# A change to a kernel

A Trainium2 kernel in raw Bass. Each change is traced through the code before it is run; then its result is given, and at the end why.

## The inputs

From the reference program:

~~~python
kernel_name = 'mk_conv_preact_d1_conv_nchw128_225164'
_drawn_inputs = setup_inputs
def setup_inputs(seed: int = 0):
    np.random.seed(seed)
    _w = jnp.asarray
    def _rec_inputs():
        import jax
        import jax.numpy as jnp
        _gk = jax.random.key(seed)
        x = -0.0002091 + 1 * jax.random.normal(jax.random.fold_in(_gk, 1), (64, 128, 56, 56), jnp.float32)
        return x
    x = _rec_inputs()
    def _L0_conv_setup():
        import jax, jax.numpy as jnp
        import numpy as np
        BN_EPS = 1e-05
        def binary_activation(x):
            out_fwd = jnp.sign(x)
            m1 = (x < -1.0).astype(x.dtype)
            m2 = (x < 0.0).astype(x.dtype)
            m3 = (x < 1.0).astype(x.dtype)
            out1 = -1.0 * m1 + (x * x + 2.0 * x) * (1.0 - m1)
            out2 = out1 * m2 + (-x * x + 2.0 * x) * (1.0 - m2)
            out3 = out2 * m3 + 1.0 * (1.0 - m3)
            return jax.lax.stop_gradient(out_fwd - out3) + out3
        def binary_conv3x3(x, w, stride=1):
            scale = jax.lax.stop_gradient(jnp.mean(jnp.abs(w), axis=(1, 2, 3), keepdims=True))
            bw_no_grad = jax.lax.stop_gradient(scale * jnp.sign(w))
            cw = jnp.clip(w, -1.0, 1.0)
            bw = bw_no_grad - jax.lax.stop_gradient(cw) + cw
            return jax.lax.conv_general_dilated(x, bw, window_strides=(stride, stride), padding=[(1, 1), (1, 1)], dimension_numbers=('NCHW', 'OIHW', 'NCHW'))
        def batchnorm_inference(y, gamma, beta, mean, var):
            inv = gamma * jax.lax.rsqrt(var + BN_EPS)
            return y * inv[None, :, None, None] + (beta - mean * inv)[None, :, None, None]
        key = jax.random.key(seed)
        k1, k2, k3 = jax.random.split(key, 3)
        N, Cin, Cout, H, W = (64, 128, 128, 56, 56)
        x = jax.random.normal(k1, (N, Cin, H, W), dtype=jnp.float32)
        weight = jax.random.normal(k2, (Cout, Cin, 3, 3), dtype=jnp.float32) * 0.1
        gamma = jnp.ones((Cout,), dtype=jnp.float32)
        beta = jnp.zeros((Cout,), dtype=jnp.float32)
        bn_mean = jnp.zeros((Cout,), dtype=jnp.float32)
        bn_var = jax.random.uniform(k3, (Cout,), dtype=jnp.float32)
        return {'x': x, 'weight': weight, 'gamma': gamma, 'beta': beta, 'bn_mean': bn_mean, 'bn_var': bn_var}
    _L0_conv_all = _L0_conv_setup()
    _L0_conv_in = {k: v for k, v in _L0_conv_all.items() if k in ('weight', 'gamma', 'beta', 'bn_mean', 'bn_var', )}
    del _L0_conv_all
    return {
        "x": x,
        "L0_conv_weight": _L0_conv_in["weight"],
        "L0_conv_gamma": _L0_conv_in["gamma"],
        "L0_conv_beta": _L0_conv_in["beta"],
        "L0_conv_bn_mean": _L0_conv_in["bn_mean"],
        "L0_conv_bn_var": _L0_conv_in["bn_var"],
    }
def setup_inputs(seed=0):
    import zlib
    import numpy as np
    out = dict(_drawn_inputs(seed))
    spreads = {'L0_conv_gamma': (1.0, 0.2), 'L0_conv_beta': (0.0, 0.513), 'L0_conv_bn_mean': (0.0, 0.328)}
    factors = {}
    for name, (base, spread) in spreads.items():
        noise = np.random.default_rng([zlib.crc32(name.encode()), seed]).standard_normal(out[name].shape)
        drawn = base * np.exp(spread * noise) if base else spread * noise
        out[name] = jnp.asarray(drawn.astype(out[name].dtype))
    for name, factor in factors.items():
        out[name] = (out[name] * factor).astype(out[name].dtype)
    return out
~~~

## The kernel

This version passes the check below.

~~~python
from contextlib import ExitStack
import concourse.bass as bass
from concourse import mybir
F32 = mybir.dt.float32
F32R = mybir.dt.float32r
BF16 = mybir.dt.bfloat16
FP16 = mybir.dt.float16
FP8 = mybir.dt.float8e4
ALU = mybir.AluOpType
ACT = mybir.ActivationFunctionType
AX_X = mybir.AxisListType.X
GN_EPS = 1e-5
BN_EPS = 1e-5
GROUPS = 32
B = 3072.0
def gn_binary_conv_kernel(nc: bass.Bass, x: bass.AP, weight: bass.AP, gamma: bass.AP, beta: bass.AP,
                          bn_mean: bass.AP, bn_var: bass.AP, out: bass.AP):
    N, C, H, W = x.shape
    O, _, KH, KW = weight.shape
    assert C == 128 and O == 128 and KH == 3 and KW == 3 and H % 8 == 0 and N % 2 == 0
    CG = C // GROUPS
    HW = H * W
    TAPS = KH * KW
    TERMS = C * TAPS
    assert 2 * TERMS < B and TERMS * (B + 1) < 2 ** 24
    UNIT = 2.0 ** -20
    TICK = 2.0 ** -24
    assert TERMS < 2048 and B * UNIT / TICK < 65504
    P = N // 2
    NB = 6
    ROWS = 8
    CHUNK = ROWS * W
    CHUNKS = H // ROWS
    GR = [(0, 4), (4, 7)]
    G = len(GR)
    PKR = [(0, 28), (28, 56)]
    PKN = len(PKR)
    PIECE = 448
    DPIECES = HW // PIECE
    TUP = 2 * DPIECES
    JP = 2
    JN = HW // JP
    WP = W + 2
    TURNS = 4
    assert CHUNKS == 7 and CHUNK <= 512 and DPIECES * PIECE == HW and JP * JN == HW
    x_v = x.rearrange("n c h w -> n c (h w)")
    out_v = out.rearrange("n c h w -> n c (h w)")
    w_v = weight.rearrange("o c kh kw -> o (c kh kw)")
    taps = [(ky, kx) for ky in range(KH) for kx in range(KW)]
    def there(n):
        return 0 <= n < P
    with ExitStack() as ctx:
        def sb(name, shape, dt=F32):
            return ctx.enter_context(nc.sbuf_tensor(name, shape, dt))
        def psum(name, shape, dt=F32):
            return ctx.enter_context(nc.psum_tensor(name, shape, dt))
        def sem(name):
            return ctx.enter_context(nc.semaphore(name))
        xt = [sb(f"xt{i}", [C, 2, HW]) for i in range(NB)]
        s = sb("s", [C, 2, H, W], FP8)
        pk = [sb(f"pk{i}", [C, H + 2, WP], F32R) for i in range(2)]
        bot = sb("bot", [O, HW], FP16)
        junk = sb("junk", [C, HW], FP8)
        tuples = [sb(f"tuples{i}", [C, TUP, 3]) for i in range(2)]
        chan = [sb(f"chan{i}", [C, 2, 3]) for i in range(2)]
        spread = sb("spread", [C, 2, CG, 3])
        group = [sb(f"group{i}", [C, 2, 2]) for i in range(2)]
        vare = sb("vare", [C, 2])
        rstd = sb("rstd", [C, 2])
        xscale = sb("xscale", [C, 2])
        mr = sb("mr", [C, 2])
        xbias = sb("xbias", [C, 2])
        ident = sb("ident", [C, C], BF16)
        negb = sb("negb", [C, C], FP16)
        same = sb("same", [C, GROUPS, CG])
        place = sb("place", [C, CG])
        halfneg = sb("halfneg", [C, 2])
        gneps = sb("gneps", [C, 2])
        one = sb("one", [C, 2])
        wraw = xt[NB - 1][:, 1, 0:C * TAPS]
        wsign = xt[NB - 1][:, 1, C * TAPS:C * TAPS * 3 // 2].bitcast(BF16).rearrange("o (c t) -> o c t", t=TAPS)
        wT = sb("wT", [C, TAPS, O], F32R)
        wsum = sb("wsum", [O, 1])
        bn = sb("bn", [O, 4])
        bnvare = sb("bnvare", [O, 1])
        bnr = sb("bnr", [O, 1])
        inv = sb("inv", [O, 1])
        minv = sb("minv", [O, 1])
        obias = sb("obias", [O, 2])
        wmean = sb("wmean", [O, 2])
        oscale = [sb(f"oscale{i}", [O, 1]) for i in range(2)]
        conv = psum("conv", [O, CHUNKS, 512])
        small = psum("small", [C, 512])
        x_loaded = [[sem(f"x_loaded{i}_{h}") for h in range(2)] for i in range(NB)]
        stored = [[sem(f"stored{i}_{h}") for h in range(2)] for i in range(NB)]
        w_loaded = sem("w_loaded")
        bn_loaded = sem("bn_loaded")
        pool_step = sem("pool_step")
        ident_ready = sem("ident_ready")
        same_ready = sem("same_ready")
        bn_ready = sem("bn_ready")
        w_signed = sem("w_signed")
        w_turned = sem("w_turned")
        w_ready = sem("w_ready")
        const_ready = sem("const_ready")
        place_ready = sem("place_ready")
        wmean_ready = sem("wmean_ready")
        oscale_ready = sem("oscale_ready")
        act_mean = sem("act_mean")
        act_square = sem("act_square")
        pieces_done = sem("pieces_done")
        chan_ready = sem("chan_ready")
        spread_ready = sem("spread_ready")
        summed = sem("summed")
        group_ready = sem("group_ready")
        vare_ready = sem("vare_ready")
        rstd_ready = sem("rstd_ready")
        mr_ready = sem("mr_ready")
        affine_ready = sem("affine_ready")
        signed = sem("signed")
        scaled = sem("scaled")
        packed = sem("packed")
        sums_done = sem("sums_done")
        bot_ready = sem("bot_ready")
        top_ready = sem("top_ready")
        top_done = sem("top_done")
        bot_done = sem("bot_done")
        block = ctx.enter_context(nc.Block())
        @block.sync
        def _(sp):
            def weights():
                sp.dma_start(wraw, w_v).then_inc(w_loaded, 16)
            def load(n, h):
                b = n % NB
                if n >= NB:
                    sp.wait_ge(stored[b][h], 16 * G * (n // NB))
                elif n == NB - 1 and h == 1:
                    sp.wait_ge(w_signed, 2)
                    sp.wait_ge(w_turned, 1)
                sp.dma_start(xt[b][:, h, :], x_v[2 * n + h]).then_inc(x_loaded[b][h], 16)
            def store_first(n, g):
                lo, hi = GR[g][0] * CHUNK, GR[g][1] * CHUNK
                sp.wait_ge(top_done, G * n + g + 1)
                sp.dma_start(out_v[2 * n, :, lo:hi], xt[n % NB][:, 0, lo:hi]).then_inc(stored[n % NB][0], 16)
            def store_second(n, g):
                lo, hi = GR[g][0] * CHUNK, GR[g][1] * CHUNK
                sp.wait_ge(bot_done, G * n + g + 1)
                sp.dma_start(out_v[2 * n + 1, :, lo:hi], xt[n % NB][:, 1, lo:hi]).then_inc(stored[n % NB][1], 16)
            weights()
            for n in range(NB):
                load(n, 0)
                load(n, 1)
            for n in range(0, P + 2, 2):
                for m in (n, n + 1):
                    if there(m - 1):
                        store_first(m - 1, 1)
                        store_second(m - 1, 1)
                    if there(m):
                        store_first(m, 0)
                        store_second(m, 0)
                for m in (n + NB - 1, n + NB):
                    if NB <= m < P:
                        load(m, 0)
                        load(m, 1)
            for b in range(NB):
                for h in range(2):
                    sp.wait_ge(stored[b][h], 16 * G * ((P - 1 - b) // NB + 1))
        @block.gpsimd
        def _(pool):
            count = [0]
            def chain(ins):
                count[0] += 1
                ins.then_inc(pool_step, 1)
                pool.wait_ge(pool_step, count[0])
            chain(pool.memset(ident[:, :], 0.0))
            pool.affine_select(out=ident[:, :], in_=ident[:, :], compare_op=ALU.not_equal, fill=1.0, base=0,
                               pattern=[[-1, C]], channel_multiplier=1).then_inc(ident_ready, 1)
            chain(pool.memset(same[:, :, :], 1.0))
            chain(pool.affine_select(out=same[:, :, :], in_=same[:, :, :], compare_op=ALU.is_ge, fill=0.0, base=0,
                                     pattern=[[-CG, GROUPS], [0, CG]], channel_multiplier=1))
            pool.affine_select(out=same[:, :, :], in_=same[:, :, :], compare_op=ALU.is_ge, fill=0.0, base=CG - 1,
                               pattern=[[CG, GROUPS], [0, CG]], channel_multiplier=-1).then_inc(same_ready, 1)
            chain(pool.memset(halfneg[:, :], -0.5))
            chain(pool.memset(gneps[:, :], GN_EPS))
            chain(pool.memset(one[:, :], 1.0))
            pool.wait_ge(bn_loaded, 64)
            chain(pool.tensor_scalar(bnvare[:, :], bn[:, 3:4], BN_EPS, None, ALU.add))
            chain(pool.tensor_tensor(bnr[:, :], bnvare[:, :], halfneg[:, 0:1], ALU.pow))
            chain(pool.tensor_tensor(inv[:, :], bnr[:, :], bn[:, 0:1], ALU.mult))
            chain(pool.tensor_tensor(minv[:, :], inv[:, :], bn[:, 2:3], ALU.mult))
            chain(pool.tensor_tensor(obias[:, 0:1], bn[:, 1:2], minv[:, :], ALU.subtract))
            pool.tensor_tensor(obias[:, 1:2], bn[:, 1:2], minv[:, :], ALU.subtract).then_inc(bn_ready, 1)
            pool.wait_ge(bn_ready, 1)
            def parameters(n):
                pool.wait_ge(group_ready, 2 * (n + 1))
                pool.tensor_tensor(vare[:, :], group[n % 2][:, :, 1], gneps[:, :], ALU.add).then_inc(vare_ready, 1)
                pool.wait_ge(vare_ready, n + 1)
                pool.tensor_tensor(rstd[:, :], vare[:, :], halfneg[:, :], ALU.pow).then_inc(rstd_ready, 1)
                pool.wait_ge(rstd_ready, n + 1)
                pool.tensor_tensor(mr[:, :], group[n % 2][:, :, 0], rstd[:, :], ALU.mult).then_inc(mr_ready, 1)
                pool.tensor_tensor(xscale[:, :], rstd[:, :], one[:, :], ALU.add).then_inc(affine_ready, 1)
                pool.wait_ge(mr_ready, n + 1)
                pool.tensor_tensor(xbias[:, :], obias[:, :], mr[:, :], ALU.subtract).then_inc(affine_ready, 1)
                pool.wait_ge(affine_ready, 2 * (n + 1))
            def scale(n, h):
                pool.wait_ge(signed, 2 * n + h + 1)
                for q in range(JP):
                    part = xt[n % NB][:, h, q * JN:(q + 1) * JN]
                    pool.tensor_scalar(part, part, xscale[:, h:h + 1], xbias[:, h:h + 1], ALU.mult, ALU.add)\
                        .then_inc(scaled, 1)
            def spread_out(n):
                if n >= 1:
                    pool.wait_ge(summed, n)
                pool.wait_ge(act_square, n + 1)
                pool.wait_ge(chan_ready, n + 1)
                pool.tensor_tensor(spread[:, :, :, :], chan[n % 2][:, :, :].unsqueeze(2).to_broadcast([C, 2, CG, 3]),
                                   place[:, :].unsqueeze(1).unsqueeze(3).to_broadcast([C, 2, CG, 3]), ALU.mult)\
                    .then_inc(spread_ready, 1)
            pool.wait_ge(place_ready, 1)
            spread_out(0)
            spread_out(1)
            for n in range(P):
                parameters(n)
                scale(n, 0)
                scale(n, 1)
                if there(n + 2):
                    spread_out(n + 2)
        @block.scalar
        def _(act):
            for i, vec in enumerate((gamma, beta, bn_mean, bn_var)):
                act.dma_start(bn[:, i:i + 1], vec.rearrange("(c a) -> c a", a=1)).then_inc(bn_loaded, 16)
            def weights():
                act.wait_ge(w_loaded, 16)
                act.activation(wsign.rearrange("o c t -> o (c t)"), wraw, ACT.Sign).then_inc(w_signed, 1)
                act.activation(wraw, wraw, ACT.Abs, accum_out=wsum[:, :]).then_inc(w_signed, 1)
            def mean(n):
                b = n % NB
                if n >= 2:
                    act.wait_ge(spread_ready, n - 1)
                if n >= 1:
                    act.wait_ge(act_square, n)
                act.wait_ge(x_loaded[b][0], 16 * (n // NB + 1))
                act.activation(junk[:, :], xt[b][:, 0, :], ACT.Copy, saturate=False, scale=1.0 / HW,
                               accum_out=chan[n % 2][:, 0, 1:2]).then_inc(act_mean, 1)
            def squares(n):
                act.wait_ge(act_mean, n + 1)
                act.activation(junk[:, :], xt[n % NB][:, 0, :], ACT.Square, saturate=False, scale=-1.0,
                               bias=chan[n % 2][:, 0, 1:2], accum_out=chan[n % 2][:, 0, 2:3]).then_inc(act_square, 1)
            def sign(n, h):
                act.wait_ge(group_ready, 2 * n + h + 1)
                if n >= 1:
                    act.wait_ge(packed, PKN * n)
                act.activation(s[:, h, :, :].rearrange("c h w -> c (h w)"), xt[n % NB][:, h, :], ACT.Sign, saturate=False, scale=-1.0,
                               bias=group[n % 2][:, h, 0:1]).then_inc(signed, 1)
            def second(n, g):
                lo, hi = GR[g]
                act.wait_ge(sums_done, G * n + g + 1)
                if n >= 1:
                    act.wait_ge(bot_done, G * (n - 1) + g + 1)
                    act.wait_ge(top_ready, G * (n - 1) + g + 1)
                act.activation(bot[:, lo * CHUNK:hi * CHUNK].rearrange("o (q m) -> o q m", q=hi - lo),
                               conv[:, lo:hi, 0:CHUNK], ACT.Copy, scale=TICK / (B * UNIT)).then_inc(bot_ready, 1)
            act.wait_ge(const_ready, 1)
            for n in range(-3, P):
                if n == -3:
                    weights()
                if there(n):
                    second(n, 0)
                if there(n + 2):
                    squares(n + 2)
                if there(n + 3):
                    mean(n + 3)
                if there(n):
                    second(n, 1)
                if there(n + 2):
                    sign(n + 2, 0)
                    sign(n + 2, 1)
        @block.tensor
        def _(pe):
            pe.wait_ge(ident_ready, 1)
            pe.wait_ge(w_signed, 1)
            for t in range(TAPS):
                turned = conv[:, t // TURNS, :].bitcast(BF16)[:, (t % TURNS) * O:(t % TURNS + 1) * O]
                last = pe.transpose(turned, wsign[:, :, t], ident[:, :])
            last.then_inc(w_turned, 1)
            pe.wait_ge(same_ready, 1)
            pe.wait_ge(const_ready, 2)
            def sum_group(n):
                pe.wait_ge(spread_ready, n + 1)
                if n >= 1:
                    pe.wait_ge(group_ready, 2 * n)
                pe.matmul(small[:, 0:2 * CG * 3], same[:, :, :].rearrange("c g k -> c (g k)"),
                          spread[:, :, :, :].rearrange("c i k j -> c (i k j)"), start=True, stop=True)\
                    .then_inc(summed, 1)
            def sums(n, c):
                g = [lo <= c < hi for lo, hi in GR].index(True)
                need = [hi >= min(H, ROWS * (c + 1) + 1) for lo, hi in PKR].index(True) + 1
                pe.wait_ge(packed, PKN * n + need)
                if n >= 1:
                    pe.wait_ge(top_done, G * (n - 1) + g + 1)
                for t in range(TAPS):
                    ky, kx = taps[t]
                    last = pe.matmul(conv[:, c, 0:CHUNK], wT[:, t, :],
                                     pk[n % 2][:, c * ROWS + ky:(c + 1) * ROWS + ky, kx:kx + W],
                                     start=(t == 0), stop=(t == TAPS - 1))
                if c + 1 == GR[g][1]:
                    last.then_inc(sums_done, 1)
            def take_out(n, g):
                pe.wait_ge(bot_ready, G * n + g + 1)
                for c in range(*GR[g]):
                    last = pe.matmul(conv[:, c, 0:CHUNK], negb[:, :], bot[:, c * CHUNK:(c + 1) * CHUNK],
                                     start=False, stop=True, skip_group_check=True)
                last.then_inc(top_ready, 1)
            for n in range(-1, P + 1):
                if n == 0:
                    pe.wait_ge(w_ready, 1)
                if there(n):
                    sums(n, 0)
                if there(n + 1):
                    sum_group(n + 1)
                if there(n):
                    sums(n, 1)
                if there(n - 1):
                    take_out(n - 1, 1)
                if there(n):
                    sums(n, 2)
                    sums(n, 3)
                    sums(n, 4)
                    take_out(n, 0)
                    sums(n, 5)
                    sums(n, 6)
        @block.vector
        def _(dve):
            for b in range(2):
                dve.memset(pk[b][:, 0:1, :].bitcast(F32), 0.0)
                dve.memset(pk[b][:, H + 1:H + 2, :].bitcast(F32), 0.0)
                dve.memset(pk[b][:, 1:H + 1, 0:1].bitcast(F32), 0.0)
                dve.memset(pk[b][:, 1:H + 1, WP - 1:WP].bitcast(F32), 0.0)
                dve.memset(chan[b][:, 0, 0:1], float(HW))
                last = dve.memset(chan[b][:, 1, 0:1], 1.0)
            last.then_inc(const_ready, 1)
            dve.wait_ge(ident_ready, 1)
            dve.tensor_scalar(negb[:, :], ident[:, :], -B * UNIT / TICK, None, ALU.mult).then_inc(const_ready, 1)
            dve.tensor_reduce(place[:, :], ident[:, :].rearrange("c (g k) -> c k g", k=CG), AX_X, ALU.add)\
                .then_inc(place_ready, 1)
            dve.wait_ge(place_ready, 1)
            def weights():
                dve.wait_ge(w_turned, 1)
                for t in range(0, TAPS, TURNS):
                    m = min(TURNS, TAPS - t)
                    last = dve.tensor_scalar(wT[:, t:t + m, :].rearrange("c t o -> c (t o)"),
                                             conv[:, t // TURNS, :].bitcast(BF16)[:, 0:m * O], UNIT, None, ALU.mult)
                last.then_inc(w_ready, 1)
                dve.wait_ge(w_signed, 2)
                for i, step in enumerate((UNIT, TICK)):
                    last = dve.tensor_scalar(wmean[:, i:i + 1], wsum[:, :], -1.0 / (TERMS * step), None, ALU.mult)
                last.then_inc(wmean_ready, 1)
                dve.wait_ge(wmean_ready, 1)
                dve.wait_ge(bn_ready, 1)
                for i in range(2):
                    last = dve.tensor_tensor(oscale[i][:, :], wmean[:, i:i + 1], inv[:, :], ALU.mult)
                last.then_inc(oscale_ready, 1)
                dve.wait_ge(oscale_ready, 1)
            def pieces(n):
                b = n % NB
                dve.wait_ge(x_loaded[b][1], 16 * (n // NB + 1))
                for i in range(DPIECES):
                    last = dve.bn_stats(tuples[n % 2][:, 2 * i:2 * i + 2, :].rearrange("c k j -> c (k j)"),
                                        xt[b][:, 1, i * PIECE:(i + 1) * PIECE])
                last.then_inc(pieces_done, 1)
            def channel_tuples(n):
                dve.wait_ge(pieces_done, n + 1)
                dve.bn_aggr(chan[n % 2][:, 1, 1:3], tuples[n % 2][:, :, :].rearrange("c k j -> c (k j)"))\
                    .then_inc(chan_ready, 1)
            def group_mean(n):
                if n >= 2:
                    dve.wait_ge(signed, 2 * (n - 1))
                    dve.wait_ge(affine_ready, 2 * (n - 1))
                dve.wait_ge(summed, n + 1)
                for h in range(2):
                    dve.bn_aggr(group[n % 2][:, h, :], small[:, h * CG * 3:(h + 1) * CG * 3]).then_inc(group_ready, 1)
            def pack(n, p):
                dve.wait_ge(signed, 2 * (n + 1))
                if n >= 2:
                    dve.wait_ge(sums_done, G * (n - 1))
                lo, hi = PKR[p]
                dve.scalar_tensor_tensor(out=pk[n % 2][:, 1 + lo:1 + hi, 1:1 + W], in0=s[:, 1, lo:hi, :], scalar=B,
                                         in1=s[:, 0, lo:hi, :], op0=ALU.mult, op1=ALU.add).then_inc(packed, 1)
            def finish_first(n, g):
                lo, hi = GR[g]
                dve.wait_ge(scaled, 2 * JP * n + JP)
                dve.wait_ge(top_ready, G * n + g + 1)
                part = xt[n % NB][:, 0, lo * CHUNK:hi * CHUNK].rearrange("o (q m) -> o q m", q=hi - lo)
                dve.scalar_tensor_tensor(out=part, in0=conv[:, lo:hi, 0:CHUNK], scalar=oscale[0][:, 0:1], in1=part,
                                         op0=ALU.mult, op1=ALU.add).then_inc(top_done, 1)
            def finish_second(n, g):
                lo, hi = GR[g][0] * CHUNK, GR[g][1] * CHUNK
                dve.wait_ge(scaled, 2 * JP * (n + 1))
                dve.wait_ge(bot_ready, G * n + g + 1)
                part = xt[n % NB][:, 1, lo:hi]
                dve.scalar_tensor_tensor(out=part, in0=bot[:, lo:hi], scalar=oscale[1][:, 0:1], in1=part,
                                         op0=ALU.mult, op1=ALU.add).then_inc(bot_done, 1)
            for n in range(-2, P + 1):
                if n == -2:
                    weights()
                if there(n + 1):
                    group_mean(n + 1)
                if there(n + 2):
                    pieces(n + 2)
                    channel_tuples(n + 2)
                if there(n - 1):
                    finish_first(n - 1, 1)
                    finish_second(n - 1, 1)
                if there(n + 1):
                    pack(n + 1, 0)
                if there(n):
                    finish_first(n, 0)
                    finish_second(n, 0)
                if there(n + 1):
                    pack(n + 1, 1)
_INS = ['x', 'L0_conv_weight', 'L0_conv_gamma', 'L0_conv_beta', 'L0_conv_bn_mean', 'L0_conv_bn_var']
_OUTS = [((64, 128, 56, 56), 'float32')]
def kernel(**inputs):
    import numpy as _np
    import concourse.bacc as _bacc
    from concourse import mybir as _mybir
    from concourse.bass_utils import run_bass_kernel_spmd as _run
    nc = _bacc.Bacc("TRN2", target_bir_lowering=False, num_devices=1)
    arrays, args = {}, []
    for name in _INS:
        a = _np.ascontiguousarray(inputs[name])
        arrays[f"in_{name}_dram"] = a
        args.append(nc.dram_tensor(f"in_{name}_dram", a.shape, _mybir.dt.from_np(a.dtype), kind="ExternalInput").ap())
    for i, (shape, dtype) in enumerate(_OUTS):
        dt = _mybir.dt.from_np(_np.dtype(dtype))
        args.append(nc.dram_tensor(f"out_{i}_dram", shape, dt, kind="ExternalOutput").ap())
    gn_binary_conv_kernel(nc, *args)
    r = _run(nc, [arrays], core_ids=[0])
    got = tuple(r.results[0][f"out_{i}_dram"] for i in range(len(_OUTS)))
    return got[0]
~~~

## The check

Each version is built for the chip and then run in the instruction-level simulator with its race detector on. The run must end, and the outputs must be finite and agree with the reference within bounds. A version can fail by a data race, a semaphore race, a deadlock, NaN or inf, wrong values, a read of memory that it has not written, or a refusal by the build. The simulator fills memory that was never written with NaN and refuses most reads of bytes that still belong to an earlier tile. The race detector takes semaphore waits and drains, with what follows from them, as order. Queue order serves between TensorE's matmuls and transposes, except in the row-tile case below; on another engine it does not order a compute instruction's write after an earlier compute instruction's read, whatever the distance. It also counts as data races, when nothing orders them, two engines on one PSUM bank and 32-partition quadrant, reads included; two matmuls from different row tiles of one tiling mode into one bank and quadrant; and two Pool instructions in which different Q7 cores both read or both write the same 16 partitions, the cores being counted from each operand's start partition. A wait on an engine's compute instruction covers its earlier compute instructions. Most reads of SBUF or PSUM bytes last written under another tensor's name are refused, padding included.

## Change 1, to the kernel above

~~~diff
--- before.py
+++ after.py
@@ -65,18 +65,17 @@
         chan = [sb(f"chan{i}", [C, 2, 3]) for i in range(2)]
         spread = sb("spread", [C, 2, CG, 3])
         group = [sb(f"group{i}", [C, 2, 2]) for i in range(2)]
-        vare = sb("vare", [C, 2])
-        rstd = sb("rstd", [C, 2])
-        xscale = sb("xscale", [C, 2])
-        mr = sb("mr", [C, 2])
-        xbias = sb("xbias", [C, 2])
+        vare = [sb(f"vare{i}", [C, 2]) for i in range(2)]
+        rstd = [sb(f"rstd{i}", [C, 2]) for i in range(2)]
+        xscale = [sb(f"xscale{i}", [C, 2]) for i in range(2)]
+        xminus = [sb(f"xminus{i}", [C, 2]) for i in range(2)]
         ident = sb("ident", [C, C], BF16)
         negb = sb("negb", [C, C], FP16)
         same = sb("same", [C, GROUPS, CG])
         place = sb("place", [C, CG])
         halfneg = sb("halfneg", [C, 2])
-        gneps = sb("gneps", [C, 2])
-        one = sb("one", [C, 2])
+        one = sb("one", [C, 1])
+        gneps = sb("gneps", [C, 1])
         wraw = xt[NB - 1][:, 1, 0:C * TAPS]
         wsign = xt[NB - 1][:, 1, C * TAPS:C * TAPS * 3 // 2].bitcast(BF16).rearrange("o (c t) -> o c t", t=TAPS)
         wT = sb("wT", [C, TAPS, O], F32R)
@@ -86,7 +85,7 @@
         bnr = sb("bnr", [O, 1])
         inv = sb("inv", [O, 1])
         minv = sb("minv", [O, 1])
-        obias = sb("obias", [O, 2])
+        ominus = sb("ominus", [O, 1])
         wmean = sb("wmean", [O, 2])
         oscale = [sb(f"oscale{i}", [O, 1]) for i in range(2)]
         conv = psum("conv", [O, CHUNKS, 512])
@@ -115,7 +114,6 @@
         group_ready = sem("group_ready")
         vare_ready = sem("vare_ready")
         rstd_ready = sem("rstd_ready")
-        mr_ready = sem("mr_ready")
         affine_ready = sem("affine_ready")
         signed = sem("signed")
         scaled = sem("scaled")
@@ -181,32 +179,25 @@
             pool.affine_select(out=same[:, :, :], in_=same[:, :, :], compare_op=ALU.is_ge, fill=0.0, base=CG - 1,
                                pattern=[[CG, GROUPS], [0, CG]], channel_multiplier=-1).then_inc(same_ready, 1)
             chain(pool.memset(halfneg[:, :], -0.5))
+            chain(pool.memset(one[:, :], 1.0))
             chain(pool.memset(gneps[:, :], GN_EPS))
-            chain(pool.memset(one[:, :], 1.0))
             pool.wait_ge(bn_loaded, 64)
             chain(pool.tensor_scalar(bnvare[:, :], bn[:, 3:4], BN_EPS, None, ALU.add))
             chain(pool.tensor_tensor(bnr[:, :], bnvare[:, :], halfneg[:, 0:1], ALU.pow))
             chain(pool.tensor_tensor(inv[:, :], bnr[:, :], bn[:, 0:1], ALU.mult))
             chain(pool.tensor_tensor(minv[:, :], inv[:, :], bn[:, 2:3], ALU.mult))
-            chain(pool.tensor_tensor(obias[:, 0:1], bn[:, 1:2], minv[:, :], ALU.subtract))
-            pool.tensor_tensor(obias[:, 1:2], bn[:, 1:2], minv[:, :], ALU.subtract).then_inc(bn_ready, 1)
-            pool.wait_ge(bn_ready, 1)
-            def parameters(n):
-                pool.wait_ge(group_ready, 2 * (n + 1))
-                pool.tensor_tensor(vare[:, :], group[n % 2][:, :, 1], gneps[:, :], ALU.add).then_inc(vare_ready, 1)
+            pool.tensor_tensor(ominus[:, :], minv[:, :], bn[:, 1:2], ALU.subtract).then_inc(bn_ready, 1)
+            def deviation(n):
                 pool.wait_ge(vare_ready, n + 1)
-                pool.tensor_tensor(rstd[:, :], vare[:, :], halfneg[:, :], ALU.pow).then_inc(rstd_ready, 1)
-                pool.wait_ge(rstd_ready, n + 1)
-                pool.tensor_tensor(mr[:, :], group[n % 2][:, :, 0], rstd[:, :], ALU.mult).then_inc(mr_ready, 1)
-                pool.tensor_tensor(xscale[:, :], rstd[:, :], one[:, :], ALU.add).then_inc(affine_ready, 1)
-                pool.wait_ge(mr_ready, n + 1)
-                pool.tensor_tensor(xbias[:, :], obias[:, :], mr[:, :], ALU.subtract).then_inc(affine_ready, 1)
-                pool.wait_ge(affine_ready, 2 * (n + 1))
+                if n >= 2:
+                    pool.wait_ge(affine_ready, 3 * (n - 1))
+                pool.tensor_tensor(rstd[n % 2][:, :], vare[n % 2][:, :], halfneg[:, :], ALU.pow).then_inc(rstd_ready, 1)
             def scale(n, h):
                 pool.wait_ge(signed, 2 * n + h + 1)
+                pool.wait_ge(affine_ready, 3 * (n + 1))
                 for q in range(JP):
                     part = xt[n % NB][:, h, q * JN:(q + 1) * JN]
-                    pool.tensor_scalar(part, part, xscale[:, h:h + 1], xbias[:, h:h + 1], ALU.mult, ALU.add)\
+                    pool.tensor_scalar(part, part, xscale[n % 2][:, h:h + 1], xminus[n % 2][:, h:h + 1], ALU.mult, ALU.subtract)\
                         .then_inc(scaled, 1)
             def spread_out(n):
                 if n >= 1:
@@ -218,9 +209,11 @@
                     .then_inc(spread_ready, 1)
             pool.wait_ge(place_ready, 1)
             spread_out(0)
+            deviation(0)
             spread_out(1)
             for n in range(P):
-                parameters(n)
+                if there(n + 1):
+                    deviation(n + 1)
                 scale(n, 0)
                 scale(n, 1)
                 if there(n + 2):
@@ -252,6 +245,23 @@
                     act.wait_ge(packed, PKN * n)
                 act.activation(s[:, h, :, :].rearrange("c h w -> c (h w)"), xt[n % NB][:, h, :], ACT.Sign, saturate=False, scale=-1.0,
                                bias=group[n % 2][:, h, 0:1]).then_inc(signed, 1)
+            def variance(n):
+                act.wait_ge(group_ready, 2 * (n + 1))
+                if n >= 2:
+                    act.wait_ge(rstd_ready, n - 1)
+                act.activation(vare[n % 2][:, :], group[n % 2][:, :, 1], ACT.Identity, bias=gneps[:, 0:1])\
+                    .then_inc(vare_ready, 1)
+            def affine(n):
+                act.wait_ge(rstd_ready, n + 1)
+                if n == 0:
+                    act.wait_ge(bn_ready, 1)
+                if n >= 2:
+                    act.wait_ge(scaled, 2 * JP * (n - 1))
+                act.activation(xscale[n % 2][:, :], rstd[n % 2][:, :], ACT.Identity, bias=one[:, 0:1])\
+                    .then_inc(affine_ready, 1)
+                for h in range(2):
+                    act.activation(xminus[n % 2][:, h:h + 1], group[n % 2][:, h, 0:1], ACT.Identity,
+                                   scale=rstd[n % 2][:, h:h + 1], bias=ominus[:, 0:1]).then_inc(affine_ready, 1)
             def second(n, g):
                 lo, hi = GR[g]
                 act.wait_ge(sums_done, G * n + g + 1)
@@ -273,7 +283,9 @@
                 if there(n):
                     second(n, 1)
                 if there(n + 2):
+                    variance(n + 2)
                     sign(n + 2, 0)
+                    affine(n + 2)
                     sign(n + 2, 1)
         @block.tensor
         def _(pe):
@@ -375,7 +387,7 @@
             def group_mean(n):
                 if n >= 2:
                     dve.wait_ge(signed, 2 * (n - 1))
-                    dve.wait_ge(affine_ready, 2 * (n - 1))
+                    dve.wait_ge(affine_ready, 3 * (n - 1))
                 dve.wait_ge(summed, n + 1)
                 for h in range(2):
                     dve.bn_aggr(group[n % 2][:, h, :], small[:, h * CG * 3:(h + 1) * CG * 3]).then_inc(group_ready, 1)
~~~

### Trace

1. Hunks in order.
   - Buffers: `vare`, `rstd`, `xscale` become pairs indexed by `n % 2`. `xminus` (a pair) replaces `xbias`, and `mr` goes. `one` and `gneps` shrink to [C, 1].
   - `ominus` [O, 1] replaces `obias` [O, 2].
   - Semaphore `mr_ready` goes.
   - Pool: `parameters` is replaced by `deviation`. The wait on `bn_ready` goes. `scale` waits on `affine_ready` and subtracts `xminus`.
   - Pool order: `deviation(0)` sits between the first spreads, and `deviation(n + 1)` comes before `scale(n, ·)`.
   - Scalar: new `variance` and `affine`, placed around `sign(n + 2, 0)`.
   - Vector: `group_mean` waits for `3 * (n - 1)` instead of `2 * (n - 1)`.

2. Arithmetic. The old form was x·xscale + (beta − minv − mean·rstd). Now `ominus` = minv − beta. The activation gives `rstd`·mean + `ominus`, since ScalarE computes func(scale·in + bias) (the Trainium skill, "ScalarE: Activation LUTs"). So `xminus` = mean·rstd + minv − beta, the negative of the old bias. `ALU.mult, ALU.subtract` then gives x·xscale − xminus, the same value. `xscale` = rstd + 1 through `bias=one[:, 0:1]`, and `vare` = var + eps through `gneps`. The slice `group[n % 2][:, :, 1]` is column 1 of each half, the variance, as before.

3. Operand legality. `ACT.Identity` takes [128, 1] pointers for scale and bias; that page allows per-partition pointer operands for both. Everything is fp32 in SBUF and starts at partition 0. The input `[:, :, 1]` is a [C, 2] pattern with step 2 in the free dimension, and its output is [C, 2]. `xminus[n % 2][:, h:h + 1]` is [C, 1] in and out. The Pool instructions touch only SBUF. Space: `xt` 150528 bytes, `pk` 26912, `s` and `bot` 12544, `junk` 3136, `wT` 4608, the rest about 2 KiB. That is near 200000 bytes against about 212992, so tens of added bytes do not matter.

4. Do `gneps` and `one` reach ScalarE in time? Nothing in `variance` waits directly on Pool's setup. Pool writes them in `chain(...)`, which blocks on `pool_step` until the memset is complete. Only afterwards does Pool issue `spread_out(0)` with its `spread_ready` increment. TensorE waits `spread_ready` 1 and raises `summed`; VectorE waits `summed` 1 and raises `group_ready`; `variance(0)` waits `group_ready` 2. The chain covers both constants. For `ominus`, `affine(0)` waits `bn_ready` 1 explicitly, and later trips come after it on the same queue.

5. Does removing Pool's own `wait_ge(bn_ready, 1)` expose something? Its purpose was Pool reading `obias`; Pool no longer reads `ominus`. VectorE reads `inv` after its own `bn_ready` wait, and `inv` was chained before. `minv` is chained before the instruction that writes `ominus`. No reader is left uncovered.

6. `vare` pair. `variance(0)` and `variance(1)` write slots 0 and 1. `variance(2)` rewrites slot 0 after `act.wait_ge(rstd_ready, 1)`, which is `deviation(0)` complete, so its read of slot 0 is over. That read waited `vare_ready` 1, so the earlier write is ordered too. At n = 31 the wait is 30, which is `deviation(29)`, the previous reader of slot 1.

7. `rstd` pair. `deviation(2)` rewrites slot 0 after `affine_ready` 3, the three increments of `affine(0)`, all readers of slot 0. `affine(0)` itself waited `rstd_ready` 1, so the write-after-write is ordered. `affine(n)` waits `rstd_ready` n + 1, and only Pool raises that semaphore. At n = 31, `deviation` waits 90 = 3·30, all of `affine(29)`.

8. `xscale` and `xminus` pairs. `affine(2)` waits `scaled` 2·2·1 = 4, and `scale(0, 0)` plus `scale(0, 1)` give four increments. At n = 31 it waits 120 = 4·30, the end of `scale(29, 1)`. Reading: `scale(0, ·)` waits `affine_ready` 3 and `scale(31, ·)` waits 96 = 3·32, the full count. The two `xminus` columns within one `affine` are different bytes.

9. `group` pair. Slot 0 is rewritten by `group_mean(2)`. Readers from trip 0 are `variance(0)`, both signs and `affine(0)`. The waits are `signed` 2 and `affine_ready` 3. `variance(0)` is an earlier ScalarE instruction than both, and it also precedes `affine(0)` through `vare_ready`, `rstd_ready`. Would the old constant 2 have sufficed? The third increment is the h = 1 column, so 3 per trip is the right count for all of `affine`; the old constant would have been covered too, since `signed` 2 is raised by `sign(0, 1)`, which ScalarE issues after `affine(0)`. Reading `group` in `affine(n)` follows `variance`'s wait for `group_ready` 2(n + 1).

10. Did `parameters`' removed `group_ready` wait protect `xt`? `scale(n, h)` still waits `signed` 2n + h + 1, which sits after `group_ready`, and through `spread_ready` and `chan_ready` after `bn_stats` read half 1. `mean` and `squares` on half 0 precede the sign on ScalarE. The in-place writes remain ordered.

11. Deadlock at the start. Pool: `spread_out(0)`, then `deviation(0)` waiting `vare_ready` 1. ScalarE at n = −2 runs `squares(0)`, `mean(1)`, `variance(0)`; `mean(1)` needs `act_square` 1 and a load only. `group_ready` 2 needs `spread_ready` 1, already issued. `affine(0)` then needs `deviation(0)`, which proceeds, and `sign(0, 1)` follows. Can `spread_out(1)` come this late? It needs `act_square` 2, from ScalarE at n = −1 after `sign(0, 1)`, and `chan_ready` 2, from VectorE at n = −1 before `pack(0, 0)`. Both come.

12. Next trip. Pool's `deviation(1)` now stands before `scale(0, ·)`. It needs `group_ready` 4, VectorE's `group_mean(1)` at n = 0, after `pack(0, 1)`; that needs `summed` 2, from `sum_group(1)` after `sums(0, 0)`, needing `packed` 1 and `spread_ready` 2. None of these needs `scaled`. `finish_first(0, 0)`, which does, stands after `group_mean(1)`.

13. Middle trip, n = 10. `deviation(11)` needs `variance(11)`, at ScalarE trip 9 after `second(9, 0)` and `second(9, 1)`. Those need `sums_done` 20, hence `top_done` through `finish_first(8, 1)`, needing scale 8, done in Pool trip 8. `second(9, 1)` also needs `bot_done` 18 and `top_ready` 18, belonging to image 8. It also needs `group_mean(11)` at VectorE trip 10, after `finish_second(9, 0)`, needing scale 9 from Pool trip 9. `sum_group(11)` needs `spread_out(11)`, also Pool trip 9. Everything lies before Pool trip 10. `affine(11)` waits `scaled` 40, scale 9, likewise earlier. `sign(11, 0)` needs `packed` 22, `pack(10, 1)` at VectorE trip 9. No cycle forms.

14. Last trips. `deviation(31)` runs at Pool n = 30; at n = 31 the guard skips it and `scale(31, ·)` waits `affine_ready` 96, reached by ScalarE at n = 29. Each changed semaphore (`vare_ready`, `rstd_ready`, `affine_ready`) is raised by one engine only, so no wait can be met by a rival increment.

15. Weighing. No fault was found in counts, slots, constants or wait cycles. The riskiest new access is ScalarE's read of `gneps` in `variance(0)`, with no direct wait; `act.wait_ge(group_ready, 2 * (n + 1))` closes it through the `spread_ready` chain. Residual doubt lies in the builder's view of `ACT.Identity` with two pointer operands. The forecast is a pass.

Verdict before the run: it passes the check (chance of passing: 95 in 100).

### Result

The version passed the check.

## Why change 1 passed

A near version deadlocked:

~~~text
DeadlockException: Deadlock detected!
simulate(): machine quiescent with 35 timeline(s) still parked — deadlock:
  core 0 I-1858: parked on SemWait { wait: SyncWait { sync_type: semaphore, id: 149, ant_name: Some("packed"), wait_mode: sem_ge_imm, wait_value: Some(1), wait_reg: None }, receive_overhead_ns: 29 }
  core 0 I-473: parked on SemWait { wait: SyncWait { sync_type: semaphore, id: 138, ant_name: Some("act_square"), wait_mode: sem_ge_imm, wait_value: Some(2), wait_reg: None }, receive_overhead_ns: 8 }
[cut]
~~~

From that version to this one:

~~~diff
--- before.py
+++ after.py
@@ -210,7 +210,9 @@
             pool.wait_ge(place_ready, 1)
             spread_out(0)
+            deviation(0)
             spread_out(1)
             for n in range(P):
-                deviation(n)
+                if there(n + 1):
+                    deviation(n + 1)
                 scale(n, 0)
                 scale(n, 1)
~~~

The place most easily broken was the position of `deviation` in Pool's queue. ScalarE's `affine(n)` waits `act.wait_ge(rstd_ready, n + 1)`, which only `deviation(n)` raises, and it stands in front of `sign(n, 1)` and of the next trip's `squares(n + 1)`. Pool's `spread_out(n + 1)` waits `act_square` for n + 2, which that `squares(n + 1)` raises. So `deviation(n)` must be issued before `spread_out(n + 1)`.

The near version queued `spread_out(1)` ahead of `deviation(0)`. Pool waits `act_square` 2, ScalarE waits `rstd_ready` 1, and neither moves. The message fits: the `act_square` wait for 2 is likely `spread_out(1)`, and the `packed` wait for 1 is `sums(0, 0)`, starved because `pack(0, 0)` needs `signed` 2. The rstd wait is not in the printed part.

Here `deviation(0)` before `spread_out(1)` breaks the first cycle. `deviation(n + 1)` before `scale(n, 0)` keeps it ahead of `spread_out(n + 2)` on every later trip. With only `deviation(0)` moved up, and `deviation(n)` for n ≥ 1 left at the head of trip n, `spread_out(2)` would meet the same cycle at `deviation(1)` (not run). The deciding rule, that a queued wait blocks what stands behind it, comes from the code's waits and order, and the message agrees.

On a chip. No chip run of this version is shown, and a pass in the simulator leaves that open.

The trace in hindsight. Step 11 decided it: it puts `deviation(0)` ahead of `spread_out(1)` and finds `act_square` 2 raised "after `sign(0, 1)`".

Step 13 leaves one edge out: `spread_out(11)` needs `squares(11)`, behind `affine(10)` on ScalarE, hence `deviation(10)`, which Pool trip 9 issues first. Step 15 ranks the read of `gneps` as riskiest, while the near run shows that the queue position of `deviation` was the more fragile point.

The pass settles step 15's doubt about the builder accepting `ACT.Identity` with two pointer operands. No step rested on left-out lines.

To carry over. When a small computation moves from one engine to another and hands a value back and forth, check that each producer is queued ahead of any wait on its own engine that depends on the consumer's later instructions, for the prologue and for a middle trip.
